# A change to a kernel

A Trainium2 kernel in raw Bass. Each change is traced through the code before it is run; then its result is given, and at the end why.

## The inputs

From the reference program:

~~~python
kernel_name = 'mk_seq_postln_d1_jaxref_r4_40f791'
~~~

The reference program's inputs, by name, type and shape:

~~~text
L0_attn_hidden_states: float32 [16, 512, 256]
L0_attn_Wq: float32 [256, 256]
L0_attn_bq: float32 [256]
L0_attn_Wk: float32 [256, 256]
L0_attn_bk: float32 [256]
L0_attn_Wv: float32 [256, 256]
L0_attn_bv: float32 [256]
L0_attn_Wo: float32 [256, 256]
L0_attn_bo: float32 [256]
L0_ffn_w_gate: float32 [704, 256]
L0_ffn_w_up: float32 [704, 256]
L0_ffn_w_down: float32 [256, 704]
~~~

## The kernel

This version passes the check below. Parts that the changes do not touch are left out, as marked.

~~~python
from contextlib import ExitStack
import concourse.bass as bass
from concourse import mybir
F32 = mybir.dt.float32
F32R = mybir.dt.float32r
BF16 = mybir.dt.bfloat16
U8 = mybir.dt.uint8
U32 = mybir.dt.uint32
I32 = mybir.dt.int32
ALU = mybir.AluOpType
ACT = mybir.ActivationFunctionType
AX_X = mybir.AxisListType.X
P = 128
T = 4
HD = 16
BLK = 16
FEPS = 1e-6
LN_EPS = 1e-5
TINY = 1e-12
SHY = 1.0 + 2.0 ** -22
NEWTON = 3
BOWL = (4.0 / 3.0) ** 0.5
STEP = 8.0
FLOOR = 84.0
LN_OPS = 4 + 3 * NEWTON
LN_A = ((0, 16), (16, 16), (32, 16), (48, 16))
LN_B = ((0, 16), (16, 16), (32, 16), (48, 8), (56, 4), (60, 4))
def need(eng, sem, count):
    if not (isinstance(count, int) and count <= 0):
        eng.wait_ge(sem, count)
def layer_kernel(nc, x_tok, x_feat, Wq, bq, Wk, bk, Wv, bv, Wo, bo, w_ffn, I, out):
    D, TOK = x_feat.shape
    NT = TOK // P
    NS = NT // T
    KC = D // P
    HB = P // HD
    NH = D // HD
    NW = w_ffn.shape[0]
    IC = NW // 3
    IP = IC * P
    DC = IC // KC
    HALF = I // 2
    NB = I // BLK
    XB = D // BLK
    with ExitStack() as ctx:
        def sb(name, shape, dt=F32):
            return ctx.enter_context(nc.sbuf_tensor(name, shape, dt))
        def sem(name):
            return ctx.enter_context(nc.semaphore(name))
        res = sb("res", [P, NT * D])
        row_sum, row_sq = (sb(f"row_{k}", [P, 2 * NT]) for k in ("sum", "sq"))
        dump = sb("dump", [P, D])
        rstd = sb("rstd", [P, NT])
        nbias = sb("nbias", [P, NT])
        ln_v = sb("ln_v", [P, 4 * T])
        ln_h = sb("ln_h", [P, 4 * T], U32)
        ln_t = sb("ln_t", [P, 4 * T])
        ln_u = sb("ln_u", [P, 4 * T])
        ident = sb("ident", [P, P])
        mask = sb("mask", [P, KC, P])
        qkv_hi = sb("qkv_hi", [P, KC, 3 * D], F32R)
        qkv_lo = sb("qkv_lo", [P, KC, 3 * D], F32R)
        bias_b = sb("bias_b", [P, 2 * D])
        bias_r = sb("bias_r", [P, D], F32R)
        ones_r = sb("ones_r", [P, P], F32R)
        wo = sb("wo", [P, KC, D])
        bo_b = sb("bo_b", [P, D])
        wf_hi = sb("wf_hi", [P, KC, NW * P], F32R)
        wf_lo = sb("wf_lo", [P, KC, NW * P], F32R)
        SCRATCH = 15616
        scratch = sb("scratch", [P, SCRATCH])
        taken = [0]
        rounded = sb("rounded", [P, 20 * KC * P], F32R)
        taken_r = [0]
        def cube_r(a, b):
            at = taken_r[0]
            taken_r[0] = at + a * b
            return rounded[:, at:at + a * b].rearrange("p (a b) -> p a b", a=a)
        def part(words, dt=F32):
            at = taken[0]
            taken[0] = at + words
            assert taken[0] <= SCRATCH
            view = scratch[:, at:at + words]
            return view if dt == F32 else view.bitcast(dt)
        def cube(a, b):
            return part(a * b).rearrange("p (a b) -> p a b", a=a)
# ... lines 87 to 89 left out
        feat = [part(2 * D) for _ in range(2)]
        prob = [part(2 * NH * (HD + 1)).rearrange("p (h e) -> p h e", e=HD + 1) for _ in range(2)]
        v_sb = [part(D) for _ in range(2)]
        hmax, hsum, hrec = ([part(2 * NH) for _ in range(2)] for _ in range(3))
        kv_m = cube(KC, P)
        until_post = taken[0]
        x_in = [part(D) for _ in range(T)]
        until_x_in = taken[0]
        x_bo = [part(D) for _ in range(T)]
        until_x_bo = taken[0]
        xt_hi = [cube_r(KC, P) for _ in range(T)]
# ... lines 101 to 104 left out
        c_lo = cube_r(KC, D)
        w_raw = part(D)
        w_xn = part(D)
        w_y = part(D // 4, U8)
        w_mg, w_c, w_g = (part(D // 2, BF16) for _ in range(3))
        w_q = part(D)
        w_mx, w_sc, w_s2, w_inv = (part(XB) for _ in range(4))
        e_xn = [part(2 * D) for _ in range(2)]
        e_y = [part(D // 2, U8) for _ in range(2)]
        e_mg, e_c, e_g = ([part(D, BF16) for _ in range(2)] for _ in range(3))
        e_mx, e_sc, e_s2, e_inv = ([part(2 * XB) for _ in range(2)] for _ in range(4))
        xq = part(T * D)
        hc = [part(I // 2, BF16) for _ in range(2)]
        hq = [part(IP) for _ in range(2)]
        taken[0] = taken_r[0] = 0
        xqt_hi = [cube_r(KC, P) for _ in range(2)]
        xqt_lo = [cube_r(KC, P) for _ in range(2)]
        hqt_hi = [cube_r(IC, P) for _ in range(2)]
        hqt_lo = [cube_r(IC, P) for _ in range(2)]
        assert taken_r[0] <= 16 * KC * P
        gated = [part(HALF) for _ in range(2)]
        hid, hxn = ([part(I) for _ in range(2)] for _ in range(2))
        hy = [part(I // 4, U8) for _ in range(2)]
        hmg = [part(I // 2, BF16) for _ in range(2)]
        bmx, bsc, bs2, binv = ([part(NB) for _ in range(2)] for _ in range(4))
        assert taken[0] <= until_post
        taken[0] = until_post
        o_t = [part(D) for _ in range(T)]
        assert taken[0] <= until_x_in
        taken[0] = until_x_in
        hg = [part(I // 2, BF16) for _ in range(2)]
        assert taken[0] <= until_x_bo
        bank = [ctx.enter_context(nc.psum_tensor(f"bank{k}", [P, 512], F32)) for k in range(6)]
        wide = ctx.enter_context(nc.psum_tensor("wide", [P, 1024], F32))
# ... lines 139 to 142 left out
        pxt, pd = bank[4], bank[5]
        ld_qkv, ld_bias, ld_wo, st_out = [sem(f"ld_qkv{k}") for k in range(3)], [sem("ld_bqk"), sem("ld_bv")], sem("ld_wo"), [sem(f"st_out{k}") for k in range(T)]
        ld_w = sem("ld_w")
        ld_xt = [sem(f"ld_xt{k}") for k in range(T)]
        ld_x = [sem(f"ld_x{k}") for k in range(T)]
        consts = sem("consts")
        wq_hi_s, wq_lo_s, bias_s, opened = sem("wq_hi_s"), sem("wq_lo_s"), sem("bias_s"), sem("opened")
        w_max, w_s2s, w_invs, w_scs, w_xns, w_ys, w_mgs, w_cs, w_gs, w_qs, w_t, w_his, w_los = (
            sem(f"w_{k}") for k in "max s2 inv sc xn y mg c g q t hi lo".split())
        a_xhi, a_xlo, a_xbo, a_seed, a_qk, a_qkv, a_max, a_sub, a_exp, a_v, a_sum, a_rec, a_feat = (
            sem(f"a_{k}") for k in "xhi xlo xbo seed qk qkv max sub exp v sum rec feat".split())
        a_post, a_qhi, a_qlo, a_kvm, a_c, a_chi, a_clo, a_out, a_res, a_sq, a_ln, a_x1 = (
            sem(f"a_{k}") for k in "post qhi qlo kvm c chi clo out res sq ln x1".split())
        e_max, e_s2s, e_invs, e_scs, e_xns, e_ys, e_mgs, e_cs, e_gs, x_q = (
            sem(f"e_{k}") for k in "max s2 inv sc xn y mg c g q".split())
        x_t, x_hi, x_lo = sem("x_t"), sem("x_hi"), sem("x_lo")
        gu_a, gu_b, si_a, si_b, h_a, h_b, h_max, h_s2, h_inv, h_sc, h_xn, h_y, h_mg, h_c, h_g, h_q = (
            sem(f"b_{k}") for k in
            "gua gub sia sib ha hb hmax hs2 hinv hsc hxn hy hmg hc hg hq".split())
        h_t, h_hi, h_lo, d_s, y_s, y_sq, y_ln, y_o = (
            sem(f"b_{k}") for k in "ht hhi hlo d y ysq yln yo".split())
        block = ctx.enter_context(nc.Block())
        A_FROM, A_LOOP, A_TO = -1, (4, NS - 1), NS + 7
        B_FROM, B_LOOP, B_TO = -2, (6, NS - 2), NS + 3
        JOIN = NS + 1
        A_LN, B_LN = 8, 6
        def ready(m, batches, lag):
            spans = [count for _, count in batches[1:]] + [batches[-1][1]]
            return [(g, first + k) for g, (first, count) in enumerate(batches) for k in range(count)
                    if first + count + lag + 2 + k * spans[g] // count == m]
        def live(i, t, ahead=0):
            return not isinstance(i, int) or 0 <= T * i + t + ahead < NT
        def live_seq(i, ahead=0, count=NS):
            return not isinstance(i, int) or 0 <= i + ahead < count
        def pair(i, t, ahead):
            return 2 * i + (t + ahead) // 2, (t + ahead) // 2 % 2
        def run(eng, attention, ffn):
            for i in range(A_FROM, A_LOOP[0]):
                attention(i)
# ... lines 182 to 194 left out
        def w_bank(i):
            return pkv if isinstance(i, int) and i > NS else pc
        def rows(m):
            return bass.ds(m * D, D)
        def heads(ap):
            return ap.rearrange("p (h d) -> p h d", d=HD)
        def blocks(ap):
            return ap.rearrange("p (b e) -> p b e", e=BLK)
        def over(ap, n, e=BLK):
            return ap.unsqueeze(2).broadcast_to((P, n, e))
        @block.sync
        def _(sp):
            def weights(k, w):
                sp.dma_start(w_qkv[:, :, k * D:(k + 1) * D],
                             w.rearrange("(c p) n -> p c n", p=P)).then_inc(ld_qkv[k], 16)
            def bias(k, b):
                sp.dma_start(bias_b[:, k * D:(k + 1) * D],
                             b.rearrange("(a n) -> a n", a=1).broadcast_to((P, D))).then_inc(ld_bias[0], 16)
            def loads(i, steps=range(T)):
                for t in steps:
# ... lines 215 to 237 left out
            sp.dma_start(wo[:, :, :], Wo.rearrange("(c p) n -> p c n", p=P)).then_inc(ld_wo, 16)
            sp.dma_start(bo_b[:, :], bo.rearrange("(a n) -> a n", a=1).broadcast_to((P, D))).then_inc(ld_wo, 16)
            for i in range(1, A_LOOP[0]):
                loads(i)
# ... lines 242 to 245 left out
            def stores(i):
                for t in range(T):
                    m = T * i + t
                    sp.wait_ge(y_o, m + 1)
                    sp.dma_start(out[bass.ds(m * P, P), :], o_t[t]).then_inc(st_out[t], 16)
# ... lines 251 to 255 left out
        def _(pool):
# ... lines 257 to 277 left out
            pool.memset(hq[0][:, I:IP], 0.0)
            pool.memset(hq[1][:, I:IP], 0.0).then_inc(consts, 1)
            def attention(i, steps=range(T)):
                for t in steps:
                    m = T * i + t
                    if live(i, t, -2):
# ... lines 284 to 286 left out
                        pool.tensor_tensor(heads(feat[b]), prob[b][:, :, 0:HD], over(hrec[b], 2 * NH, HD),
                                           ALU.mult).then_inc(a_feat, 1)
                    if live(i, t, 2):
                        s = (t + 2) % T
# ... lines 291 to 305 left out
                    if t == 0 and live_seq(i, 0, NW):
                        need(pool, w_invs, i + 1)
                        need(pool, w_cs, i)
                        need(pool, w_ys, i)
                        pool.tensor_tensor(blocks(w_xn), blocks(w_raw), over(w_inv, XB), ALU.mult).then_inc(w_xns, 1)
                    if t == 3 and live_seq(i, 0, NW):
                        need(pool, w_t, i)
                        need(pool, w_scs, i + 1)
                        need(pool, w_gs, i + 1)
                        pool.tensor_tensor(blocks(w_q), blocks(w_g), over(w_sc, XB), ALU.mult).then_inc(w_qs, 1)
            def ffn(i, steps=range(T)):
                for t in steps:
                    m = T * i + t
                    b, b1 = t % 2, (t + 1) % 2
                    if isinstance(i, int) and (i, t) == (0, 0):
                        pool.wait_ge(a_feat, NT)
                        pool.wait_ge(a_post, NT)
                        pool.wait_ge(a_c, NS)
                    if live(i, t, -2):
                        need(pool, h_xn, m - 1)
                        need(pool, h_g, m - 3)
                        need(pool, h_mg, m - 1)
                        pool.tensor_tensor(hc[b], hxn[b], hmg[b], ALU.add).then_inc(h_c, 1)
                    if live(i, t, 2):
                        s = (t + 2) % T
                        p, e = pair(i, t, 2)
                        half = slice(t % 2 * D, (t % 2 + 1) * D)
                        scales = slice(t % 2 * XB, (t % 2 + 1) * XB)
                        need(pool, e_gs, p + 1)
                        need(pool, x_t, m + 2 - T + 1)
                        need(pool, e_scs, p + 1)
                        pool.tensor_tensor(blocks(xq[:, s * D:(s + 1) * D]), blocks(e_g[e][:, half]),
                                           over(e_sc[e][:, scales], XB), ALU.mult).then_inc(x_q, 1)
                    if live(i, t, -1):
                        need(pool, h_q, m - 2)
                        need(pool, h_c, m - 2)
                        need(pool, h_y, m - 2)
                        need(pool, h_inv, m)
                        pool.tensor_tensor(blocks(hxn[b1]), blocks(hid[b1]), over(binv[b1], NB),
                                           ALU.mult).then_inc(h_xn, 1)
                        pool.tensor_scalar(bsc[b1], bmx[b1], 1.0 / 6.0, TINY, ALU.mult, ALU.max).then_inc(h_sc, 1)
                    if live(i, t, -2):
                        need(pool, h_sc, m - 1)
                        need(pool, h_t, m - 3)
                        need(pool, h_g, m - 1)
                        pool.tensor_tensor(blocks(hq[b][:, 0:I]), blocks(hg[b]), over(bsc[b], NB),
                                           ALU.mult).then_inc(h_q, 1)
                    if t % 2 and live(i, t, 5):
                        p, e = pair(i, t, 5)
                        need(pool, e_invs, p + 1)
                        need(pool, e_cs, p - 1)
                        need(pool, e_ys, p - 1)
                        pool.tensor_tensor(blocks(e_xn[e]), blocks(res[:, bass.ds(p * 2 * D, 2 * D)]),
                                           over(e_inv[e], 2 * XB), ALU.mult).then_inc(e_xns, 1)
            run(pool, attention, ffn)
        @block.scalar
        def _(act):
            def weights_hi(k):
                cols = slice(k * D, (k + 1) * D)
                act.wait_ge(ld_qkv[k], 16)
                act.activation(qkv_hi[:, :, cols], w_qkv[:, :, cols], ACT.Copy).then_inc(wq_hi_s, 1)
            def x_hi_step(n):
                s = n % T
                need(act, ld_xt[s], 16 * (n // T) + 16)
                need(act, a_qkv, n - T + 1)
                act.activation(xt_hi[s], xt_raw[s], ACT.Copy).then_inc(a_xhi, 1)
            def seed(n):
                act.activation(pqk[n % 2][:, :], bias_b[:, 0:2 * D], ACT.Copy).then_inc(a_seed, 1)
# ... lines 374 to 383 left out
            def squares(n, norm, added, sq):
                at = bass.ds(n + norm * NT, 1)
                if norm == 1 and n == 0:
                    act.wait_ge(a_sq, NT)
                need(act, sq, n)
                need(act, added, n + 1)
                act.activation(dump[:, :], res[:, rows(n)], ACT.Square, bias=row_sum[:, at], scale=-1.0 * D,
                               accum_out=row_sq[:, at]).then_inc(sq, 1)
            def normalise(n, dst, ln, count, done):
                need(act, ln, count)
                act.activation(dst, res[:, rows(n)], ACT.Identity, bias=nbias[:, bass.ds(n, 1)],
                               scale=rstd[:, bass.ds(n, 1)]).then_inc(done, 1)
            def attention(i, steps=range(T)):
                for t in steps:
                    m = T * i + t
                    b1 = (t - 1) % 2
                    def q_hi():
                        s = (t - 3) % T
                        need(act, a_post, m - 2)
                        need(act, a_out, m - 3 - T + 1)
                        act.activation(qt_hi[s], pqt[b1][:, 0:KC * P].rearrange("p (c n) -> p c n", c=KC),
                                       ACT.Copy).then_inc(a_qhi, 1)
                    if live(i, t, -1):
                        need(act, a_qkv, m)
                        need(act, a_post, m - 2)
                        act.activation(v_sb[b1], pv[:, 0:D], ACT.Copy).then_inc(a_v, 1)
                    if t == 1 and live_seq(i, 0, NW):
                        need(act, w_mgs, i)
# ... lines 412 to 424 left out
                    if live(i, t, -1):
                        need(act, a_sub, m)
                        act.activation(prob[b1][:, :, 0:HD], prob[b1][:, :, 0:HD], ACT.Exp).then_inc(a_exp, 1)
                    if m >= 1 and live(i, t, 1):
                        need(act, a_sub, m)
# ... lines 430 to 447 left out
            def ffn(i, steps=range(T)):
                for t in steps:
# ... lines 450 to 461 left out
                    if live(i, t, -1):
                        need(act, gu_b, m)
                        need(act, h_b, m - 1)
                        act.activation(gated[1], pg[1][:, 0:HALF], ACT.Silu).then_inc(si_b, 1)
                    if t % 2 == 0 and live(i, t, 4):
                        p, e = pair(i, t, 4)
                        need(act, e_xns, p + 1)
                        need(act, e_mgs, p - 1)
                        act.activation(e_y[e], e_xn[e], ACT.Square, scale=BOWL).then_inc(e_ys, 1)
                    if live(i, t, -6):
                        squares(m - 6, 1, y_s, y_sq)
# ... lines 473 to 475 left out
                    if live(i, t):
                        need(act, gu_a, m + 1)
                        need(act, h_a, m)
                        act.activation(gated[0], pg[0][:, 0:HALF], ACT.Silu).then_inc(si_a, 1)
                    if live(i, t, -3):
                        need(act, h_t, m - 2)
# ... lines 482 to 489 left out
                    if t % 2 == 0 and live(i, t, 4):
# ... lines 491 to 493 left out
                        need(act, e_gs, p - 1)
                        act.activation(e_mg[e], e_y[e], ACT.Copy, bias=FLOOR, scale=STEP).then_inc(e_mgs, 1)
                    if live(i, t, -1):
                        need(act, h_xn, m)
                        need(act, h_mg, m - 2)
                        act.activation(hy[b1], hxn[b1], ACT.Square, scale=BOWL).then_inc(h_y, 1)
                    if live(i, t, -1):
                        need(act, h_y, m)
                        need(act, h_c, m - 2)
                        need(act, h_g, m - 2)
                        act.activation(hmg[b1], hy[b1], ACT.Copy, bias=FLOOR, scale=STEP).then_inc(h_mg, 1)
            run(act, attention, ffn)
        @block.vector
        def _(dve):
# ... lines 508 to 511 left out
                                  ALU.subtract).then_inc(wq_lo_s, 1)
            dve.wait_ge(consts, 6)
            dve.wait_ge(ld_bias[1], 16)
            dve.tensor_copy(bias_r[0:1, :], bias_f[0:1, :]).then_inc(bias_s, 1)
            dve.tensor_copy(bias_r[32:33, :], bias_f[32:33, :]).then_inc(bias_s, 1)
            dve.wait_ge(bias_s, 2)
            dve.tensor_tensor(bias_r[32:33, :], bias_f[32:33, :], bias_r[32:33, :].bitcast(F32),
                              ALU.subtract).then_inc(bias_s, 1)
            def layer_norm(k, g, batches, norm, done, sq):
                n, count = batches[g]
                at = slice(n, n + count)
                stat = slice(n + norm * NT, n + count + norm * NT)
                v, h, t_, u = (x[:, 0:count] for x in (ln_v, ln_h, ln_t, ln_u))
                y = rstd[:, at]
                if k == 0:
                    if norm == 1:
                        dve.wait_ge(a_x1, n + count)
                    dve.wait_ge(sq, n + count)
                    op = dve.tensor_scalar(v, row_sq[:, stat], 1.0 / D ** 3, LN_EPS, ALU.mult, ALU.add)
                else:
                    dve.wait_ge(done, g * LN_OPS + k)
                    if k == 1:
                        op = dve.tensor_scalar(h, v.bitcast(U32), 1, None, ALU.logical_shift_right)
                    elif k == 2:
                        op = dve.tensor_scalar(y.bitcast(I32), h, -1.0, float(0x5F3759DF), ALU.mult, ALU.add)
                    elif k == LN_OPS - 1:
                        op = dve.scalar_tensor_tensor(nbias[:, at], row_sum[:, stat], -1.0 / D, y, ALU.mult, ALU.mult)
                    elif k % 3 == 0:
                        op = dve.scalar_tensor_tensor(t_, y, -0.5, y, ALU.mult, ALU.mult)
                    elif k % 3 == 1:
                        op = dve.tensor_tensor(u, t_, v, ALU.mult)
                    else:
                        op = dve.scalar_tensor_tensor(y, u, 1.5, y, ALU.add, ALU.mult)
                op.then_inc(done, 1)
            def attention(i, steps=range(T)):
                for t in steps:
                    m = T * i + t
                    b, b1 = t % 2, (t - 1) % 2
                    def ln(k):
                        for g in range(len(LN_A)):
                            at = k + 7 * (m - sum(LN_A[g]) - A_LN)
                            if k <= at < min(k + 14, LN_OPS):
                                layer_norm(at, g, LN_A, 0, a_ln, a_sq)
                    def q_lo():
                        s = (t - 3) % T
                        need(dve, a_qhi, m - 2)
                        need(dve, a_out, m - 3 - T + 1)
                        dve.tensor_tensor(qt_lo[s], pqt[b1][:, 0:KC * P].rearrange("p (c n) -> p c n", c=KC),
                                          qt_hi[s].bitcast(F32), ALU.subtract).then_inc(a_qlo, 1)
                    def residual():
                        need(dve, a_xbo, m - 6)
                        need(dve, a_out, m - 6)
                        dve.scalar_tensor_tensor(res[:, rows(m - 7)], po[:, 0:D], 1.0, x_bo[(t - 7) % T], ALU.mult, ALU.add,
                                                 accum_out=row_sum[:, m - 7:m - 6]).then_inc(a_res, 1)
                    if t < 3 and live(i, t, -3):
# ... lines 567 to 570 left out
                    if t == 3 and live_seq(i, 1, NW):
                        need(dve, ld_w, 16 * (i + 2))
                        need(dve, w_scs, i + 1)
                        need(dve, w_s2s, i + 1)
                        dve.tensor_reduce(w_mx, blocks(w_raw), axis=AX_X, op=ALU.max,
                                          apply_absolute_value=True).then_inc(w_max, 1)
                    if t == 3 and live_seq(i, 0, NW):
# ... lines 578 to 580 left out
                    if live(i, t):
                        need(dve, a_qk, m + 1)
                        need(dve, a_sub, m - 1)
                        dve.tensor_reduce(hmax[b], heads(pqk[b][:, :]), axis=AX_X, op=ALU.max).then_inc(a_max, 1)
                    ln(1)
                    if t == 3 and live_seq(i, 1, NW):
                        need(dve, w_max, i + 2)
                        need(dve, w_invs, i + 1)
                        dve.tensor_scalar(w_s2, w_mx, SHY / 6.0, TINY * SHY, ALU.mult, ALU.max).then_inc(w_s2s, 1)
                    if t == 0 and live_seq(i, 0, NW):
                        need(dve, w_max, i + 1)
                        need(dve, w_qs, i)
                        dve.tensor_scalar(w_sc, w_mx, 1.0 / 6.0, TINY, ALU.mult, ALU.max).then_inc(w_scs, 1)
                    if live(i, t, -1):
                        if (i, t) == (0, 1):
                            dve.wait_ge(consts, 6)
                        need(dve, a_exp, m)
                        need(dve, a_rec, m - 2)
                        dve.tensor_reduce(hsum[b1], prob[b1], axis=AX_X, op=ALU.add).then_inc(a_sum, 1)
                    if t == 3 and live(i, t, -7):
                        residual()
                    if t == 3 and live(i, t, -3):
# ... lines 603 to 605 left out
                    if live(i, t):
                        need(dve, a_max, m + 1)
                        need(dve, a_feat, m - 1)
                        dve.tensor_tensor(prob[b][:, :, 0:HD], heads(pqk[b][:, :]), over(hmax[b], 2 * NH, HD),
                                          ALU.subtract).then_inc(a_sub, 1)
                    ln(4)
                    if live(i, t, -1):
                        need(dve, a_sum, m)
                        need(dve, a_feat, m - 2)
                        dve.reciprocal(hrec[b1], hsum[b1]).then_inc(a_rec, 1)
                    if t == 1 and live_seq(i, -1):
                        need(dve, a_post, T * i)
                        need(dve, a_c, i - 1)
                        dve.tensor_tensor(kv_m, pkv[:, 0:KC * P].rearrange("p (c n) -> p c n", c=KC),
                                          mask[:, :, :], ALU.mult).then_inc(a_kvm, 1)
                    ln(5)
                    if t == 3 and live_seq(i, 1, NW):
                        need(dve, w_s2s, i + 2)
                        need(dve, w_xns, i + 1)
                        dve.reciprocal(w_inv, w_s2).then_inc(w_invs, 1)
                    if t == 0 and live_seq(i, -1, NW):
                        need(dve, w_his, i)
# ... lines 628 to 637 left out
            def ffn(i, steps=range(T)):
                for t in steps:
                    m = T * i + t
                    b, b1 = t % 2, (t + 1) % 2
                    if isinstance(i, int) and (i, t) == (-1, 3):
                        dve.wait_ge(a_qkv, NT)
                        dve.wait_ge(a_xlo, NT)
                    if isinstance(i, int) and (i, t) == (0, 0):
                        dve.wait_ge(a_feat, NT)
                        dve.wait_ge(a_post, NT)
                        dve.wait_ge(a_c, NS)
                    if isinstance(i, int) and (i, t) == (0, 3):
                        dve.wait_ge(a_out, NT)
                    if isinstance(i, int) and (i, t) == (0, 2):
                        dve.wait_ge(a_res, NT)
                    even, odd = t % 2 == 0, t % 2 == 1
                    def ln(k):
                        for g in range(len(LN_B)):
                            at = k + 7 * (m - sum(LN_B[g]) - B_LN)
                            if k <= at < min(k + 14, LN_OPS):
                                layer_norm(at, g, LN_B, 1, y_ln, y_sq)
                    if even and live(i, t, 6):
                        p, e = pair(i, t, 6)
                        if isinstance(i, int):
                            dve.wait_ge(a_x1, 2 * p + 2)
                        need(dve, e_scs, p - 1)
                        need(dve, e_s2s, p - 1)
                        dve.tensor_reduce(e_mx[e], blocks(res[:, bass.ds(p * 2 * D, 2 * D)]), axis=AX_X,
                                          op=ALU.max, apply_absolute_value=True).then_inc(e_max, 1)
                    if live(i, t, -1):
                        need(dve, si_b, m)
                        need(dve, h_xn, m - 2)
                        dve.tensor_tensor(hid[b1][:, HALF:I], gated[1], pu[1][:, 0:HALF], ALU.mult).then_inc(h_b, 1)
                    ln(0)
                    if live(i, t, -5):
                        need(dve, d_s, m - 4)
                        dve.scalar_tensor_tensor(res[:, rows(m - 5)], pd[:, 0:D], 1.0, res[:, rows(m - 5)], ALU.mult, ALU.add,
                                                 accum_out=row_sum[:, NT + m - 5:NT + m - 4]).then_inc(y_s, 1)
                    if even and live(i, t, 6):
                        p, e = pair(i, t, 6)
                        need(dve, e_max, p + 1)
                        need(dve, e_invs, p - 1)
                        dve.tensor_scalar(e_s2[e], e_mx[e], SHY / 6.0, TINY * SHY, ALU.mult,
                                          ALU.max).then_inc(e_s2s, 1)
                    if live(i, t, -1):
                        need(dve, h_b, m)
                        need(dve, h_sc, m - 2)
                        need(dve, h_s2, m - 2)
                        dve.tensor_reduce(bmx[b1][:, NB // 2:NB], blocks(hid[b1][:, HALF:I]), axis=AX_X, op=ALU.max,
                                          apply_absolute_value=True).then_inc(h_max, 1)
                    ln(1)
                    if odd and live(i, t, 3):
                        p, e = pair(i, t, 3)
                        need(dve, e_mgs, p + 1)
                        need(dve, e_gs, p - 1)
                        dve.tensor_tensor(e_c[e], e_xn[e], e_mg[e], ALU.add).then_inc(e_cs, 1)
                    if live(i, t, -1):
                        need(dve, h_max, 2 * m)
                        need(dve, h_inv, m - 2)
                        dve.tensor_scalar(bs2[b1], bmx[b1], SHY / 6.0, TINY * SHY, ALU.mult, ALU.max).then_inc(h_s2, 1)
                    if even and live(i, t, 6):
                        p, e = pair(i, t, 6)
                        need(dve, e_s2s, p + 1)
                        need(dve, e_xns, p - 1)
                        dve.reciprocal(e_inv[e], e_s2[e]).then_inc(e_invs, 1)
                    if odd and live(i, t, 3):
                        p, e = pair(i, t, 3)
                        need(dve, x_q, 2 * (p - 1))
                        dve.tensor_scalar(e_sc[e], e_mx[e], 1.0 / 6.0, TINY, ALU.mult, ALU.max).then_inc(e_scs, 1)
                    ln(2)
                    if live(i, t, -1):
                        need(dve, h_s2, m)
                        need(dve, h_xn, m - 2)
                        dve.reciprocal(binv[b1], bs2[b1]).then_inc(h_inv, 1)
                    if live(i, t, -2):
                        need(dve, h_c, m - 1)
                        need(dve, h_q, m - 3)
                        dve.tensor_tensor(hg[b], hc[b], hmg[b], ALU.subtract).then_inc(h_g, 1)
                    ln(3)
                    if live(i, t):
                        need(dve, si_a, m + 1)
                        need(dve, h_xn, m - 1)
                        dve.tensor_tensor(hid[b][:, 0:HALF], gated[0], pu[0][:, 0:HALF], ALU.mult).then_inc(h_a, 1)
                    ln(4)
                    if live(i, t, -3):
                        need(dve, h_hi, m - 2)
                        need(dve, d_s, m - 4)
                        dve.tensor_tensor(hqt_lo[b1][:, :, :], wide[:, 0:IP].rearrange("p (c n) -> p c n", c=IC),
                                          hqt_hi[b1][:, :, :].bitcast(F32), ALU.subtract).then_inc(h_lo, 1)
                    if live(i, t):
                        need(dve, h_a, m + 1)
                        need(dve, h_sc, m - 1)
                        need(dve, h_s2, m - 1)
                        dve.tensor_reduce(bmx[b][:, 0:NB // 2], blocks(hid[b][:, 0:HALF]), axis=AX_X, op=ALU.max,
                                          apply_absolute_value=True).then_inc(h_max, 1)
                    ln(5)
                    if live(i, t, 1):
                        need(dve, x_hi, m + 2)
                        need(dve, gu_b, m)
                        dve.tensor_tensor(xqt_lo[b1][:, :, :], pxt[:, 0:KC * P].rearrange("p (c n) -> p c n", c=KC),
                                          xqt_hi[b1][:, :, :].bitcast(F32), ALU.subtract).then_inc(x_lo, 1)
                    ln(6)
                    if odd and live(i, t, 3):
                        p, e = pair(i, t, 3)
                        need(dve, e_cs, p + 1)
                        need(dve, x_q, 2 * (p - 1))
                        dve.tensor_tensor(e_g[e], e_c[e], e_mg[e], ALU.subtract).then_inc(e_gs, 1)
            run(dve, attention, ffn)
        @block.tensor
        def _(pe):
            def three(dst, x_hi_ap, x_lo_ap, w_hi_ap, w_lo_ap, chunks, first=True):
                terms = [(x, w, c) for c in range(chunks)
                         for x, w in ((x_hi_ap, w_hi_ap), (x_hi_ap, w_lo_ap), (x_lo_ap, w_hi_ap))]
                for n, (x, w, c) in enumerate(terms):
                    last = pe.matmul(dst, x(c), w(c), start=first and n == 0, stop=n == len(terms) - 1,
                                     skip_group_check=not first)
                return last
# ... lines 755 to 761 left out
            def qkv(dst, t, lo, hi):
                return three(dst, lambda c: xt_hi[t][:, c, :], lambda c: xt_lo[t][:, c, :],
                             lambda c: qkv_hi[:, c, lo:hi], lambda c: qkv_lo[:, c, lo:hi], KC, first=False)
# ... lines 765 to 768 left out
                    def out_step():
                        s = (t - 7) % T
                        need(pe, a_qlo, m - 6)
                        need(pe, a_clo, i - 1 if t < 3 else i)
                        need(pe, a_res, m - 7)
                        three(po[:, 0:D], lambda c: qt_hi[s][:, c, :], lambda c: qt_lo[s][:, c, :],
                              lambda c: c_hi[:, c, :], lambda c: c_lo[:, c, :], KC).then_inc(a_out, 1)
# ... lines 776 to 821 left out
            def gate_up(h, b):
                for dst, at in ((pg[h], 0), (pu[h], IP)):
                    cols = slice(at + h * HALF, at + (h + 1) * HALF)
                    last = three(dst[:, 0:HALF], lambda c: xqt_hi[b][:, c, :], lambda c: xqt_lo[b][:, c, :],
                                 lambda c: wf_hi[:, c, cols], lambda c: wf_lo[:, c, cols], KC)
                return last
            def down(w):
                return lambda k: w[:, k // DC, 2 * IP + (k % DC) * D:2 * IP + (k % DC + 1) * D]
            def ffn(i, steps=range(T)):
                for t in steps:
# ... lines 832 to 846 left out
                    if live(i, t):
                        need(pe, x_lo, m + 1)
                        need(pe, h_a, m)
                        gate_up(0, b).then_inc(gu_a, 1)
                    if live(i, t, -3):
                        need(pe, h_q, m - 2)
# ... lines 853 to 869 left out
                    if live(i, t):
                        need(pe, h_b, m)
                        gate_up(1, b).then_inc(gu_b, 1)
            run(pe, attention, ffn)
_ATTN = [f"L0_attn_{n}" for n in ("Wq", "bq", "Wk", "bk", "Wv", "bv", "Wo", "bo")]
def ffn_pieces(np, gate, up, down):
    hidden, width = gate.shape
    chunks = -(-hidden // P)
    pad = np.zeros((chunks * P - hidden, width), gate.dtype)
    padded = np.concatenate([down, np.zeros((width, chunks * P - hidden), down.dtype)], axis=1)
    by_half = padded.reshape(width // P, P, 2, chunks // 2, P).transpose(3, 0, 1, 2, 4)
    rows = np.concatenate([gate, pad, up, pad, by_half.reshape(chunks * P, width)])
    return np.ascontiguousarray(rows.reshape(3 * chunks, P, width))
def kernel(**inputs):
# ... lines 884 to 894 left out
    args = [nc.dram_tensor(n, a.shape, mybir.dt.from_np(a.dtype), kind="ExternalInput").ap()
            for n, a in arrays.items()]
    out = nc.dram_tensor("out", tokens.shape, F32, kind="ExternalOutput").ap()
# ... lines 898 to 901 left out
~~~

## The check

Each version is built for the chip and then run in the instruction-level simulator with its race detector on. The run must end, and the outputs must be finite and agree with the reference within bounds. A version can fail by a data race, a semaphore race, a deadlock, NaN or inf, wrong values, a read of memory that it has not written, or a refusal by the build. The simulator fills memory that was never written with NaN and refuses most reads of bytes that still belong to an earlier tile.

## Change 1, to the kernel above

~~~diff
--- before.py
+++ after.py
@@ -23,8 +23,9 @@
 STEP = 8.0
 FLOOR = 84.0
 LN_OPS = 4 + 3 * NEWTON
-LN_A = ((0, 16), (16, 16), (32, 16), (48, 16))
-LN_B = ((0, 16), (16, 16), (32, 16), (48, 8), (56, 4), (60, 4))
+LN_SLOTS = {2: (1, 5), 3: (0, 3, 6), 4: (0, 2, 4, 6), 7: (0, 1, 2, 3, 4, 5, 6)}
+LN_A = ((0, 32, 2), (32, 16, 2), (48, 16, 4))
+LN_B = ((0, 32, 2), (32, 16, 2), (48, 8, 4), (56, 4, 7), (60, 4, 7))
 def need(eng, sem, count):
     if not (isinstance(count, int) and count <= 0):
         eng.wait_ge(sem, count)
@@ -52,10 +53,10 @@
         dump = sb("dump", [P, D])
         rstd = sb("rstd", [P, NT])
         nbias = sb("nbias", [P, NT])
-        ln_v = sb("ln_v", [P, 4 * T])
-        ln_h = sb("ln_h", [P, 4 * T], U32)
-        ln_t = sb("ln_t", [P, 4 * T])
-        ln_u = sb("ln_u", [P, 4 * T])
+        ln_v = sb("ln_v", [P, 8 * T])
+        ln_h = sb("ln_h", [P, 8 * T], U32)
+        ln_t = sb("ln_t", [P, 8 * T])
+        ln_u = sb("ln_u", [P, 8 * T])
         ident = sb("ident", [P, P])
         mask = sb("mask", [P, KC, P])
         qkv_hi = sb("qkv_hi", [P, KC, 3 * D], F32R)
@@ -112,7 +113,8 @@
         e_xn = [part(2 * D) for _ in range(2)]
         e_y = [part(D // 2, U8) for _ in range(2)]
         e_mg, e_c, e_g = ([part(D, BF16) for _ in range(2)] for _ in range(3))
-        e_mx, e_sc, e_s2, e_inv = ([part(2 * XB) for _ in range(2)] for _ in range(4))
+        e_mx, e_inv = ([part(2 * XB) for _ in range(2)] for _ in range(2))
+        e_s2 = [part(2 * XB) for _ in range(3)]
         xq = part(T * D)
         hc = [part(I // 2, BF16) for _ in range(2)]
         hq = [part(IP) for _ in range(2)]
@@ -126,7 +128,8 @@
         hid, hxn = ([part(I) for _ in range(2)] for _ in range(2))
         hy = [part(I // 4, U8) for _ in range(2)]
         hmg = [part(I // 2, BF16) for _ in range(2)]
-        bmx, bsc, bs2, binv = ([part(NB) for _ in range(2)] for _ in range(4))
+        bmx, binv = ([part(NB) for _ in range(2)] for _ in range(2))
+        bs2 = [part(11 * (NB // 11 + 1)).rearrange("p (a b) -> p a b", a=11)[:, :, 0:NB // 11] for _ in range(2)]
         assert taken[0] <= until_post
         taken[0] = until_post
         o_t = [part(D) for _ in range(T)]
@@ -153,12 +156,12 @@
             sem(f"a_{k}") for k in "xhi xlo xbo seed qk qkv max sub exp v sum rec feat".split())
         a_post, a_qhi, a_qlo, a_kvm, a_c, a_chi, a_clo, a_out, a_res, a_sq, a_ln, a_x1 = (
             sem(f"a_{k}") for k in "post qhi qlo kvm c chi clo out res sq ln x1".split())
-        e_max, e_s2s, e_invs, e_scs, e_xns, e_ys, e_mgs, e_cs, e_gs, x_q = (
-            sem(f"e_{k}") for k in "max s2 inv sc xn y mg c g q".split())
+        e_max, e_s2s, e_invs, e_xns, e_ys, e_mgs, e_cs, e_gs, x_q = (
+            sem(f"e_{k}") for k in "max s2 inv xn y mg c g q".split())
         x_t, x_hi, x_lo = sem("x_t"), sem("x_hi"), sem("x_lo")
-        gu_a, gu_b, si_a, si_b, h_a, h_b, h_max, h_s2, h_inv, h_sc, h_xn, h_y, h_mg, h_c, h_g, h_q = (
+        gu_a, gu_b, si_a, si_b, h_a, h_b, h_max, h_s2, h_inv, h_xn, h_y, h_mg, h_c, h_g, h_q = (
             sem(f"b_{k}") for k in
-            "gua gub sia sib ha hb hmax hs2 hinv hsc hxn hy hmg hc hg hq".split())
+            "gua gub sia sib ha hb hmax hs2 hinv hxn hy hmg hc hg hq".split())
         h_t, h_hi, h_lo, d_s, y_s, y_sq, y_ln, y_o = (
             sem(f"b_{k}") for k in "ht hhi hlo d y ysq yln yo".split())
         block = ctx.enter_context(nc.Block())
@@ -167,9 +170,16 @@
         JOIN = NS + 1
         A_LN, B_LN = 8, 6
         def ready(m, batches, lag):
-            spans = [count for _, count in batches[1:]] + [batches[-1][1]]
-            return [(g, first + k) for g, (first, count) in enumerate(batches) for k in range(count)
-                    if first + count + lag + 2 + k * spans[g] // count == m]
+            spans = [count for _, count, _ in batches[1:]] + [batches[-1][1]]
+            return [(g, first + k) for g, (first, count, pace) in enumerate(batches) for k in range(count)
+                    if first + count + lag + -(-LN_OPS // pace) + k * spans[g] // count == m]
+        def ln_ops(k, m, batches, lag):
+            for g, (first, count, pace) in enumerate(batches):
+                slots = LN_SLOTS[pace]
+                if k in slots:
+                    at = slots.index(k) + pace * (m - first - count - lag)
+                    if 0 <= at < LN_OPS:
+                        yield at, g
         def live(i, t, ahead=0):
             return not isinstance(i, int) or 0 <= T * i + t + ahead < NT
         def live_seq(i, ahead=0, count=NS):
@@ -333,9 +343,8 @@
                         scales = slice(t % 2 * XB, (t % 2 + 1) * XB)
                         need(pool, e_gs, p + 1)
                         need(pool, x_t, m + 2 - T + 1)
-                        need(pool, e_scs, p + 1)
                         pool.tensor_tensor(blocks(xq[:, s * D:(s + 1) * D]), blocks(e_g[e][:, half]),
-                                           over(e_sc[e][:, scales], XB), ALU.mult).then_inc(x_q, 1)
+                                           over(e_s2[p % 3][:, scales], XB), ALU.mult).then_inc(x_q, 1)
                     if live(i, t, -1):
                         need(pool, h_q, m - 2)
                         need(pool, h_c, m - 2)
@@ -343,13 +352,19 @@
                         need(pool, h_inv, m)
                         pool.tensor_tensor(blocks(hxn[b1]), blocks(hid[b1]), over(binv[b1], NB),
                                            ALU.mult).then_inc(h_xn, 1)
-                        pool.tensor_scalar(bsc[b1], bmx[b1], 1.0 / 6.0, TINY, ALU.mult, ALU.max).then_inc(h_sc, 1)
                     if live(i, t, -2):
-                        need(pool, h_sc, m - 1)
                         need(pool, h_t, m - 3)
                         need(pool, h_g, m - 1)
-                        pool.tensor_tensor(blocks(hq[b][:, 0:I]), blocks(hg[b]), over(bsc[b], NB),
+                        pool.tensor_tensor(hq[b][:, 0:I].rearrange("p (a c e) -> p a c e", a=11, e=BLK),
+                                           hg[b].rearrange("p (a c e) -> p a c e", a=11, e=BLK),
+                                           bs2[b].unsqueeze(3).broadcast_to((P, 11, NB // 11, BLK)),
                                            ALU.mult).then_inc(h_q, 1)
+                    if t % 2 == 0 and live(i, t, 6):
+                        p, e = pair(i, t, 6)
+                        need(pool, e_max, p + 1)
+                        need(pool, e_invs, p - 2)
+                        need(pool, x_q, 2 * (p - 2))
+                        pool.tensor_scalar(e_s2[p % 3], e_mx[e], SHY / 6.0, TINY * SHY, ALU.mult, ALU.max).then_inc(e_s2s, 1)
                     if t % 2 and live(i, t, 5):
                         p, e = pair(i, t, 5)
                         need(pool, e_invs, p + 1)
@@ -518,7 +533,7 @@
             dve.tensor_tensor(bias_r[32:33, :], bias_f[32:33, :], bias_r[32:33, :].bitcast(F32),
                               ALU.subtract).then_inc(bias_s, 1)
             def layer_norm(k, g, batches, norm, done, sq):
-                n, count = batches[g]
+                n, count, _ = batches[g]
                 at = slice(n, n + count)
                 stat = slice(n + norm * NT, n + count + norm * NT)
                 v, h, t_, u = (x[:, 0:count] for x in (ln_v, ln_h, ln_t, ln_u))
@@ -548,10 +563,8 @@
                     m = T * i + t
                     b, b1 = t % 2, (t - 1) % 2
                     def ln(k):
-                        for g in range(len(LN_A)):
-                            at = k + 7 * (m - sum(LN_A[g]) - A_LN)
-                            if k <= at < min(k + 14, LN_OPS):
-                                layer_norm(at, g, LN_A, 0, a_ln, a_sq)
+                        for at, g in ln_ops(k, m, LN_A, A_LN):
+                            layer_norm(at, g, LN_A, 0, a_ln, a_sq)
                     def q_lo():
                         s = (t - 3) % T
                         need(dve, a_qhi, m - 2)
@@ -590,7 +603,7 @@
                     if t == 0 and live_seq(i, 0, NW):
                         need(dve, w_max, i + 1)
                         need(dve, w_qs, i)
-                        dve.tensor_scalar(w_sc, w_mx, 1.0 / 6.0, TINY, ALU.mult, ALU.max).then_inc(w_scs, 1)
+                        dve.tensor_scalar(w_sc, w_mx, 1.0 / (6.0 * SHY), TINY / SHY, ALU.mult, ALU.max).then_inc(w_scs, 1)
                     if live(i, t, -1):
                         if (i, t) == (0, 1):
                             dve.wait_ge(consts, 6)
@@ -652,15 +665,12 @@
                         dve.wait_ge(a_res, NT)
                     even, odd = t % 2 == 0, t % 2 == 1
                     def ln(k):
-                        for g in range(len(LN_B)):
-                            at = k + 7 * (m - sum(LN_B[g]) - B_LN)
-                            if k <= at < min(k + 14, LN_OPS):
-                                layer_norm(at, g, LN_B, 1, y_ln, y_sq)
+                        for at, g in ln_ops(k, m, LN_B, B_LN):
+                            layer_norm(at, g, LN_B, 1, y_ln, y_sq)
                     if even and live(i, t, 6):
                         p, e = pair(i, t, 6)
                         if isinstance(i, int):
                             dve.wait_ge(a_x1, 2 * p + 2)
-                        need(dve, e_scs, p - 1)
                         need(dve, e_s2s, p - 1)
                         dve.tensor_reduce(e_mx[e], blocks(res[:, bass.ds(p * 2 * D, 2 * D)]), axis=AX_X,
                                           op=ALU.max, apply_absolute_value=True).then_inc(e_max, 1)
@@ -673,19 +683,17 @@
                         need(dve, d_s, m - 4)
                         dve.scalar_tensor_tensor(res[:, rows(m - 5)], pd[:, 0:D], 1.0, res[:, rows(m - 5)], ALU.mult, ALU.add,
                                                  accum_out=row_sum[:, NT + m - 5:NT + m - 4]).then_inc(y_s, 1)
-                    if even and live(i, t, 6):
-                        p, e = pair(i, t, 6)
-                        need(dve, e_max, p + 1)
-                        need(dve, e_invs, p - 1)
-                        dve.tensor_scalar(e_s2[e], e_mx[e], SHY / 6.0, TINY * SHY, ALU.mult,
-                                          ALU.max).then_inc(e_s2s, 1)
                     if live(i, t, -1):
                         need(dve, h_b, m)
-                        need(dve, h_sc, m - 2)
                         need(dve, h_s2, m - 2)
                         dve.tensor_reduce(bmx[b1][:, NB // 2:NB], blocks(hid[b1][:, HALF:I]), axis=AX_X, op=ALU.max,
                                           apply_absolute_value=True).then_inc(h_max, 1)
                     ln(1)
+                    if odd and live(i, t, 5):
+                        p, e = pair(i, t, 5)
+                        need(dve, e_s2s, p + 1)
+                        need(dve, e_xns, p - 1)
+                        dve.reciprocal(e_inv[e], e_s2[p % 3]).then_inc(e_invs, 1)
                     if odd and live(i, t, 3):
                         p, e = pair(i, t, 3)
                         need(dve, e_mgs, p + 1)
@@ -694,16 +702,8 @@
                     if live(i, t, -1):
                         need(dve, h_max, 2 * m)
                         need(dve, h_inv, m - 2)
+                        need(dve, h_q, m - 2)
                         dve.tensor_scalar(bs2[b1], bmx[b1], SHY / 6.0, TINY * SHY, ALU.mult, ALU.max).then_inc(h_s2, 1)
-                    if even and live(i, t, 6):
-                        p, e = pair(i, t, 6)
-                        need(dve, e_s2s, p + 1)
-                        need(dve, e_xns, p - 1)
-                        dve.reciprocal(e_inv[e], e_s2[e]).then_inc(e_invs, 1)
-                    if odd and live(i, t, 3):
-                        p, e = pair(i, t, 3)
-                        need(dve, x_q, 2 * (p - 1))
-                        dve.tensor_scalar(e_sc[e], e_mx[e], 1.0 / 6.0, TINY, ALU.mult, ALU.max).then_inc(e_scs, 1)
                     ln(2)
                     if live(i, t, -1):
                         need(dve, h_s2, m)
@@ -726,7 +726,6 @@
                                           hqt_hi[b1][:, :, :].bitcast(F32), ALU.subtract).then_inc(h_lo, 1)
                     if live(i, t):
                         need(dve, h_a, m + 1)
-                        need(dve, h_sc, m - 1)
                         need(dve, h_s2, m - 1)
                         dve.tensor_reduce(bmx[b][:, 0:NB // 2], blocks(hid[b][:, 0:HALF]), axis=AX_X, op=ALU.max,
                                           apply_absolute_value=True).then_inc(h_max, 1)
~~~

### Trace

1. Hunks in order.
- Constants: `LN_SLOTS` is new; `LN_A` and `LN_B` become (first, count, pace), with 32-row first batches.
- `ln_v/h/t/u` grow from 16 to 32 columns.
- `e_sc` goes; `e_s2` gets three slots. `bsc` goes; `bs2` becomes a padded [P, 11, NB//11] view.
- Semaphores `e_scs` and `h_sc` go.
- `ready` uses pace; `ln_ops` is new.
- Pool: `xq` scales by `e_s2[p % 3]`, `hq` by a 4-D `bs2`, the `bsc` write goes, and the `e_s2` write arrives from DVE.
- DVE: both `ln` helpers use `ln_ops`; `w_sc` is divided by SHY; `e_inv` moves to odd t; the `e_s2` and `e_sc` writes go; the `bs2` write gains a `h_q` wait.

2. LN scratch. The largest count is 32, and 8*T = 32, so `x[:, 0:count]` fits. LN_OPS = 4 + 9 = 13. Can two batches use `ln_v` at once? B starts at first + count + 6. The batches run at m = 38..44 (pace 2, seven steps), 54..60, 62..65 (pace 4), 66..67 and 70..71 (pace 7). A runs at 40..46, 56..62 and 72..75. No two batches within one norm overlap. Each op waits `done, g * LN_OPS + k`, which is its predecessor's completion. For B batch 1, op 0 waits for 48 squares; ACT issues row n's square at m = n + 6, so row 47 comes at m = 53, before m = 54. This closes within each norm. Whether A and B batches meet across the join depends on `run`, which is partly left out.

3. `e_s2`, three slots. Pool writes pair p at even t with ahead 6, so p = (m+6)/2. DVE reads it at the next odd t with ahead 5, the same p, after `need(dve, e_s2s, p + 1)`. Slot p % 3 last held pair p-3. `need(pool, e_invs, p - 2)` covers that pair's reciprocal and `need(pool, x_q, 2 * (p - 2))` its two scalings. Does Pool wait on itself? At m, 2*(p-2) = m + 2, and the `x_q` for row m+2 was issued earlier in the same step, making the count m + 3. That is satisfiable.

4. `e_mx`. Its only remaining reader is Pool's `e_s2`. The reduce for p waits `e_s2s, p - 1`, so pair p-2 (same slot) is finished. The reduce sits at the head of the DVE step, so Pool's `e_max, p + 1` can be met.

5. `e_s2` as the scale in `xq`. The `e_scs` wait is gone. Pool had to pass `need(pool, e_invs, p + 1)` before that pair's `e_xns`, and DVE's reciprocal waited on `e_s2s, p + 1`. Completion of the write is therefore ordered before the scaling.

6. `bs2`. The write for row m-1 now waits `h_q, m - 2`, which covers row m-3, the slot's earlier user. The `h_s2` waits before each `h_max` reduce protect `bmx`, whose other reader, `bsc`, is gone. Pool reads `bs2[b]` for row m-2 after having waited on `h_inv` for that row, and the reciprocal waited on `h_s2`. Ordered. The new `tensor_scalar` has a [P, 11, NB//11] output and a [P, NB] input; the Trainium skill does not say how the builder compares them, so no finding rests there. Removing `bsc` outweighs the padding, so space shrinks there, and both buffers of the multiply are in SBUF, legal for Pool.

7. Scales. Using SHY/6 in place of 1/6 shifts the product by 2^-22, and `w_sc` divides by SHY to offset it. That is harmless.

8. `ready` decides in what order ACT normalises rows. Formula: m = first + count + lag + ceil(13/pace) + k*spans[g]//count. For B, spans = [16, 8, 4, 4, 4].
- Batch 0: 32+6+7 = 45, k*16//32, giving m 45..60, two rows a step.
- Batch 1: 48+6+7 = 61, k*8//16, giving m 61..68.
- Batch 2: 56+6+4 = 66, k*4//8, giving m 66..69.
- Batch 3: 60+6+2 = 68, giving 68..71. Batch 4: 72..75.

Do batches overlap? At m = 66, batch 1 yields k = 10, 11 (rows 42, 43), then batch 2 yields rows 48, 49. At m = 67 come rows 44, 45, 50, 51. The order is thus 42, 43, 48, 49, 44, ... The earlier schedule gave 24..39, 40..55, 56..63, 64..67, 68..71, 72..75, with no overlap.

9. Does anything need row order? The store does: `sp.wait_ge(y_o, m + 1)`, then `sp.dma_start(out[bass.ds(m * P, P), :], o_t[t])`. `y_o` is only a count. Store 44 needs 45 increments; after rows 0..43 there are 44, and the next normalise in ACT's order is row 48. Rows 44 and 48 share `o_t[0]`, as `o_t` has T = 4 slots.

10. What holds ACT before row 48? The caller, lines 473 to 475, is left out. `normalise` itself waits only on `ln`, so the slot guard must lie in those lines; reuse of `o_t[0]` requires row 44's store, counted on `st_out[0]` as 16 * 12 = 192. With such a guard, ACT stops at row 48 until store 44 has completed, while SP stops at store 44 until `y_o` reaches 45. ACT's queue is strict FIFO according to the Trainium skill's PSUM page, so row 44's normalise, which is behind row 48's, cannot run. Neither side moves, and SP's other stores are behind store 44. A guard phrased otherwise would let row 48 pass, make `y_o` 45, and store row 48's data as row 44: wrong values or a race.

11. A likewise: batch 1 spans 63..78 and batch 2 spans 76..91 (64+8+4). Rows come as 45, 48, 46, 49, 47, 50. These are in place in `res`, with no slot to free. The pair reduce's `a_x1, 2 * p + 2` is then miscounted for pair 23: 48 is reached with row 47 undone. That reduce sits at FFN m = 40, which other waits appear to place well after the attention tail; the left-out `run` prevents a full proof.

12. Weighing. The scale buffers and scratch close. The B normalise order fails in every schedule: the count in `y_o` stops naming rows at row 48. With a per-row `st_out` guard the result is a cycle between ACT and SP, expected at row 48; this is the first certain fault. Wrong output rows come second, should the unseen guard be looser. The forecast is a hang.

Verdict before the run: it deadlocks (chance of passing: 5 in 100).

### Result

The version deadlocked.

~~~text
DeadlockException: Deadlock detected!
simulate(): machine quiescent with 5 timeline(s) still parked — deadlock:
  Core 0: ACT waits for SP, SP waits for ACT.
  Core 0: ACT is stuck at I-5635 (EventSemaphore, just before kernel.py:409): st_out0 (Sem106) is 176 and must be >= 192. SP I-458 (DMACopy, kernel.py:260) would add 16, but SP is stuck at it; 4 more instructions would add to it.
  Core 0: SP is stuck at I-458 (DMACopy, kernel.py:260): b_yo (Sem196) is 44 and must be >= 45. ACT I-5636 (Activation, kernel.py:409) would add 1, but comes 1 instruction after I-5635, where ACT is stuck; 19 more instructions would add to it.
  Core 0: DVE is stuck at I-9720 (EventSemaphore, just before kernel.py:725): b_hhi (Sem190) is 63 and must be >= 64. ACT I-5642 (Activation, kernel.py:498) would add 1, but comes 5 instructions after I-5635, where ACT is stuck.
  Core 0: PE is stuck at I-15737 (EventSemaphore, just before kernel.py:751): b_hlo (Sem191) is 63 and must be >= 64. DVE I-9721 (TensorTensor, kernel.py:725) would add 1, but comes 1 instruction after I-9720, where DVE is stuck.
  Core 0: PL is stuck at I-15770 (EventSemaphore, just after kernel.py:358): barrier_Pool_Activation_PE_DVE_SP_gather (Sem96) is 0 and must be >= 4. ACT I-15761 (Drain, just after kernel.py:409) would add 1, but comes 49 instructions after I-5635, where ACT is stuck; 3 more instructions would add to it.
~~~

## Trying a fix

Steps 8 to 10 found it. ACT, ahead of row 48, needs st_out0 at 192, which SP's store of row 44 would supply. SP waits for b_yo 45, holding 44, while row 44's normalise is queued later on ACT. DVE, PE and Pool follow. `ready` must keep row order.

~~~diff
--- before.py
+++ after.py
@@ -171,7 +171,8 @@
         A_LN, B_LN = 8, 6
         def ready(m, batches, lag):
-            spans = [count for _, count, _ in batches[1:]] + [batches[-1][1]]
-            return [(g, first + k) for g, (first, count, pace) in enumerate(batches) for k in range(count)
-                    if first + count + lag + -(-LN_OPS // pace) + k * spans[g] // count == m]
+            starts = [first + count + lag + -(-LN_OPS // pace) for first, count, pace in batches]
+            spans = [after - at for at, after in zip(starts, starts[1:])] + [batches[-1][1]]
+            return [(g, first + k) for g, (first, count, _) in enumerate(batches) for k in range(count)
+                    if starts[g] + k * spans[g] // count == m]
         def ln_ops(k, m, batches, lag):
             for g, (first, count, pace) in enumerate(batches):
~~~

Spans become differences of starts: B 16, 5, 2, 4, 4 and A 16, 13, 16. B batches then occupy steps 45..60, 61..65, 66..67, 68..71 and 72..75; A ends batch 1 at 75, before 76. Rows stay ordered and the last steps are unchanged. Up to four B rows share a step, but SP can drain their slots without later ACT work. A hidden race or value fault is the remaining risk. Chance of passing: 90 in 100.

The patched version passed the check.

The run confirms that `ready` in row order removes the deadlock, and the check found no other fault behind it; the patched version was not run on a chip. `ready` takes either `LN_A` or `LN_B`, so the patch puts the rows of both norms in order; its calls are in left-out lines, and no run tested the `LN_A` half alone. It keeps the paces and the larger batches, and gives up the even spread: up to four rows of a B batch fall in one step, where the change had two for batch 1.

## Why change 1 failed

A count in `y_o` stands for rows only while ACT normalises them in order: the store of row m takes `y_o` >= m + 1 to mean that rows 0 to m are done. That rule comes from the code. Before the change one fixed delay, `lag + 2`, made the gaps between starts equal the next batch's `count`. A chip would hang too: the waits are in the program, and ScalarE's queue is strict FIFO.

The trace in hindsight. Steps 8 to 10 decided it and hold. One clause of step 2 is too wide: a batch's op 0 (`k == 0`) waits on `sq`, not on `done`. The finding there stands, since op 10, the last reader of `ln_v`, is complete before op 11 starts. Step 10 inferred the `st_out[0]` guard from left-out lines; the message confirms its figure, so the looser-guard branch is closed.

Step 11's second fault recounts correctly: `a_x1` reaches 48 with row 47 undone. Whether it ever bites rested on the unseen `run` and is not settled. The patched version lacks it, because its batch 1 ends before batch 2 begins.

To carry over. When a change gives batches different delays, recompute each batch's start and last step and check that its last row is issued before the next batch's first row, wherever a consumer takes a semaphore count to mean rows done in order.
